# Use of symmetry inside the diagonal groups of the attention stage: block order, partial-width score and weight steps, inner mirror passes and their counters

A Trainium2 kernel in raw Bass, reviewed for correctness before it was run.

## The reference

~~~python
import numpy as np
import jax
import jax.numpy as jnp
def _softmax(x, axis=-1):
    return jax.nn.softmax(x, axis=axis)
def _gelu(x):
    return jax.nn.gelu(x, approximate=True)
def _silu(x):
    return jax.nn.silu(x)
def _sigmoid(x):
    return jax.nn.sigmoid(x)
def _layernorm(x, axis=-1, eps=1e-05):
    m = jnp.mean(x, axis=axis, keepdims=True)
    v = jnp.var(x, axis=axis, keepdims=True)
    return (x - m) / jnp.sqrt(v + eps)
def _scatter_add(tgt, idx, src, axis=0):
    return tgt.at[idx].add(src)
def _segment_sum(src, seg, n):
    return jax.ops.segment_sum(src, seg, n)
kernel_name = 'mk_adj_preln_d4_adj_r2_7409bd'
def setup_inputs(seed: int=0):
    np.random.seed(seed)
    _w = jnp.asarray
    def _rec_inputs():
        import jax
        import jax.numpy as jnp
        _gk = jax.random.key(seed)
        x = -0.0002928 + 1 * jax.random.normal(jax.random.fold_in(_gk, 1), (4096, 256), jnp.float32)
        _w = (1.0 + jnp.arange(4096, dtype=jnp.float32)) ** (-0.5)
        _w = _w / _w.mean()
        _pij = jnp.clip(0.00195312 * _w[:, None] * _w[None, :], 0.0, 1.0)
        _a = jax.random.uniform(jax.random.fold_in(_gk, 2), (4096, 4096)) < _pij
        _a = jnp.logical_or(_a, jnp.eye(4096, dtype=bool))
        _af = _a.astype(jnp.float32)
        adj = _af
        return (x, adj)
    x, adj = _rec_inputs()
    def _L0_gnn_setup():
        import jax, jax.numpy as jnp
        import numpy as np
        N = 4096
        F_IN = 256
        F_OUT = 256
        DENSITY = 0.01
        key = jax.random.key(seed)
        k_x, k_adj, k_w, k_b = jax.random.split(key, 4)
        input_features = jax.random.normal(k_x, (N, F_IN), dtype=jnp.float32)
        adj = (jax.random.uniform(k_adj, (N, N)) < DENSITY).astype(jnp.float32)
        idx = jnp.arange(N)
        adj = adj.at[idx, idx].set(1.0)
        W = jax.random.normal(k_w, (F_IN, F_OUT), dtype=jnp.float32) / np.sqrt(F_IN)
        b = jax.random.normal(k_b, (F_OUT,), dtype=jnp.float32) * 0.01
        return {'input_features': input_features, 'adj': adj, 'W': W, 'b': b}
    _L0_gnn_all = _L0_gnn_setup()
    _L0_gnn_in = {k: v for k, v in _L0_gnn_all.items() if k in ('W', 'b')}
    del _L0_gnn_all
    def _L1_gnn_setup():
        import jax, jax.numpy as jnp
        import numpy as np
        N = 4096
        IN_F = 256
        OUT_F = 256
        key = jax.random.key(seed)
        k_x, k_adj, k_w = jax.random.split(key, 3)
        x = jax.random.normal(k_x, (N, IN_F), dtype=jnp.float32)
        adj = jax.random.uniform(k_adj, (N, N), dtype=jnp.float32)
        stdv = 1.0 / np.sqrt(OUT_F)
        weight = jax.random.uniform(k_w, (IN_F, OUT_F), dtype=jnp.float32, minval=-stdv, maxval=stdv)
        return {'x': x, 'adj': adj, 'weight': weight}
    _L1_gnn_all = _L1_gnn_setup()
    _L1_gnn_in = {k: v for k, v in _L1_gnn_all.items() if k in ('weight',)}
    del _L1_gnn_all
    def _L2_gnn_setup():
        import jax, jax.numpy as jnp
        import numpy as np
        N = 4096
        DIN = 256
        DOUT = 256
        TAU = 1.0
        EPS = 1e-08
        NORM_EPS = 1e-08
        key = jax.random.key(seed)
        k1, k2, k3 = jax.random.split(key, 3)
        x = jax.random.normal(k1, (N, DIN), dtype=jnp.float32)
        adj = jax.random.uniform(k2, (N, N), dtype=jnp.float32)
        limit = float(np.sqrt(6.0 / (DIN + DOUT)))
        weight = jax.random.uniform(k3, (DIN, DOUT), dtype=jnp.float32, minval=-limit, maxval=limit)
        bias = jnp.zeros((DOUT,), dtype=jnp.float32)
        return {'x': x, 'adj': adj, 'weight': weight, 'bias': bias}
    _L2_gnn_all = _L2_gnn_setup()
    _L2_gnn_in = {k: v for k, v in _L2_gnn_all.items() if k in ('weight', 'bias')}
    del _L2_gnn_all
    def _L3_gnn_setup():
        import jax, jax.numpy as jnp
        import numpy as np
        N = 4096
        D = 256
        EPS = 1e-12
        key = jax.random.key(seed)
        k1, k2 = jax.random.split(key)
        cur = jax.random.normal(k1, (N, D), dtype=jnp.float32)
        incidence_m = jax.random.normal(k2, (N, N), dtype=jnp.float32)
        return {'cur': cur, 'incidence_m': incidence_m}
    _L3_gnn_all = _L3_gnn_setup()
    _L3_gnn_in = {k: v for k, v in _L3_gnn_all.items() if k in ()}
    del _L3_gnn_all
    return {'x': x, 'adj': adj, 'L0_gnn_W': _L0_gnn_in['W'], 'L0_gnn_b': _L0_gnn_in['b'], 'L1_gnn_weight': _L1_gnn_in['weight'], 'L2_gnn_weight': _L2_gnn_in['weight'], 'L2_gnn_bias': _L2_gnn_in['bias']}
def reference(x, adj, L0_gnn_W, L0_gnn_b, L1_gnn_weight, L2_gnn_weight, L2_gnn_bias):
    import jax
    import jax.numpy as jnp
    def _L0_gnn_ref(input_features, adj, W, b):
        import jax, jax.numpy as jnp
        import numpy as np
        N = 4096
        F_IN = 256
        F_OUT = 256
        DENSITY = 0.01
        A = (adj != 0).astype(input_features.dtype)
        hidden = input_features @ W + b
        deg = jnp.sum(A, axis=0)
        return A @ hidden / deg[:, None]
    def _L1_gnn_ref(x, adj, weight):
        import jax, jax.numpy as jnp
        import numpy as np
        N = 4096
        IN_F = 256
        OUT_F = 256
        n = adj.shape[0]
        adj_hat = adj + jnp.eye(n, dtype=adj.dtype)
        rowsum = adj_hat.sum(axis=1)
        d_inv_sqrt = jnp.power(rowsum, -0.5)
        d_inv_sqrt = jnp.where(jnp.isinf(d_inv_sqrt), 0.0, d_inv_sqrt)
        adj_norm = adj_hat * d_inv_sqrt[:, None] * d_inv_sqrt[None, :]
        support = x @ weight
        out = adj_norm @ support
        return jax.nn.relu(out)
    def _L2_gnn_ref(x, adj, weight, bias):
        import jax, jax.numpy as jnp
        import numpy as np
        N = 4096
        DIN = 256
        DOUT = 256
        TAU = 1.0
        EPS = 1e-08
        NORM_EPS = 1e-08
        h = x @ weight
        norm = jnp.linalg.norm(h, axis=1, keepdims=True)
        h_norm = h / jnp.maximum(norm, NORM_EPS)
        sim = h_norm @ h_norm.T
        attn_logits = sim / TAU + jnp.log(adj + EPS)
        attn = jax.nn.softmax(attn_logits, axis=1)
        out = attn @ h + bias
        return out
    def _L3_gnn_ref(cur, incidence_m):
        import jax, jax.numpy as jnp
        import numpy as np
        N = 4096
        D = 256
        EPS = 1e-12
        mask = incidence_m > 0
        head = jax.lax.stop_gradient(mask.astype(incidence_m.dtype))
        head = head / jnp.maximum(jnp.sqrt(jnp.sum(head * head, axis=-1, keepdims=True)), EPS)
        inc = incidence_m + head
        edge_fea = inc @ cur
        edge_degree = jnp.sum(inc, axis=-1, keepdims=True)
        return edge_fea / edge_degree
    h = jnp.maximum(_layernorm(x, axis=-1), 0.0)
    x = x + _L0_gnn_ref(h, adj, L0_gnn_W, L0_gnn_b)
    h = jnp.maximum(_layernorm(x, axis=-1), 0.0)
    x = x + _L1_gnn_ref(h, adj, L1_gnn_weight)
    h = jnp.maximum(_layernorm(x, axis=-1), 0.0)
    x = x + _L2_gnn_ref(h, adj, L2_gnn_weight, L2_gnn_bias)
    h = jnp.maximum(_layernorm(x, axis=-1), 0.0)
    x = x + _L3_gnn_ref(h, adj)
    return x
_drawn_inputs = setup_inputs
def setup_inputs(seed=0):
    import zlib
    import numpy as np
    out = dict(_drawn_inputs(seed))
    spreads = {'L2_gnn_bias': (0.0, 0.1)}
    factors = {'L0_gnn_b': 5.966}
    for name, (base, spread) in spreads.items():
        noise = np.random.default_rng([zlib.crc32(name.encode()), seed]).standard_normal(out[name].shape)
        drawn = base * np.exp(spread * noise) if base else spread * noise
        out[name] = jnp.asarray(drawn.astype(out[name].dtype))
    for name, factor in factors.items():
        out[name] = (out[name] * factor).astype(out[name].dtype)
    return out
~~~

## The kernel before

This version passed the check below.

Parts that the change does not touch are left out, as marked.

~~~python
import concourse.bass as bass
from concourse import mybir
from contextlib import ExitStack
P = 128
F32 = mybir.dt.float32
F16 = mybir.dt.float16
BF16 = mybir.dt.bfloat16
F8 = mybir.dt.float8e4
U8 = mybir.dt.uint8
I32 = mybir.dt.int32
ALU = mybir.AluOpType
ACT = mybir.ActivationFunctionType
AX = mybir.AxisListType
RMAX = bass.bass_isa.ReduceOp.max
LN_EPS = 1e-5
ATTN_EPS = 1e-8
NORM_EPS = 1e-8
HEAD_EPS = 1e-12
PSC = 2.0 ** 13
GSC = 2.0 ** 10
VSC = 16.0
EXPONENT_BITS = 0x7F800000
EDGE = 1.875
EDGE_BITS = 63.0
SEMS = """w_loaded w12_loaded b_loaded bias_loaded wmax_part wmax_all p2_clamped p2_masked p2_inv thr_step scaled_w wsc_ready
# ... lines 26 to 34 left out
piece_done3 acc_done3 epi_done3 out_stored_a out_stored_b""".split()
def since(eng, sem, count):
    if count > 0:
        eng.wait_ge(sem, count)
def gnn_kernel(nc, x, adj, w0, b0, w1, w2, bias2, out):
    N, D = x.shape
    NB = N // P
    C = D // P
    GB = 4
    NG = NB // GB
    GW = GB * P
    QW = N // 4
# ... lines 47 to 50 left out
    at_dram = nc.dram_tensor("at_dram", (NG, P, NB * GW), F8, kind="Internal").ap()
    at_t = at_dram.rearrange("g p (t c) -> g p t c", c=GW)
    with ExitStack() as ctx:
        def sb(name, shape, dt):
            return ctx.enter_context(nc.sbuf_tensor(name, shape, dt))
        sem = {n: ctx.enter_context(nc.semaphore(n)) for n in SEMS}
        x_loaded = [ctx.enter_context(nc.semaphore(f"x_loaded{i}")) for i in range(4)]
        half_loaded = [ctx.enter_context(nc.semaphore(f"half_loaded{i}")) for i in range(4)]
        at_stored = [ctx.enter_context(nc.semaphore(f"at_stored{i}")) for i in range(4)]
        a1_loaded = [ctx.enter_context(nc.semaphore(f"a1_loaded{i}")) for i in range(7)]
        c1_loaded = [ctx.enter_context(nc.semaphore(f"c1_loaded{i}")) for i in range(3)]
        c2_loaded = [ctx.enter_context(nc.semaphore(f"c2_loaded{i}")) for i in range(3)]
        a3_loaded = [ctx.enter_context(nc.semaphore(f"a3_loaded{i}")) for i in range(8)]
# ... lines 64 to 152 left out
        ps = ctx.enter_context(nc.psum_tensor("ps", [P, 8, 512], F32))
        NH = 2 * NB
        STEPS0 = NB + 4
        AHEAD0 = 6
        DSUMS = 2
        ASUMS = NB - 4 * DSUMS
# ... lines 159 to 180 left out
        def piece_count(q, r):
            return 2 * r + q + 1 if q < 2 else 4 * q + r + 1
        FIRST_LATE = NB - GB
        late_at = {"project1": {0: 28, 1: 29, 2: 30, 9: 31}, "transposes2": {2: 28, 3: 29, 6: 30, 11: 31},
                   "project2": {3: 28, 4: 29, 8: 30, 12: 31}, "transposes_n": {0: 27, 5: 28, 7: 29, 10: 30, 14: 31}}
        def ht_of(i):
            return ht[i % 2] if i < FIRST_LATE else ht_late[i % 2]
        late_banks = {}
        for n in range(NB):
            bank = 6
            for kind in ("transposes_n", "transposes2", "project2", "project1"):
                if n in late_at[kind]:
                    late_banks[kind, late_at[kind][n]] = bank
                    bank = 13 - bank
        def bank_1(i):
            return late_banks.get(("project1", i), 4)
        def bank_t(i):
            return late_banks.get(("transposes2", i), 5)
        def bank_2(i):
            return late_banks.get(("project2", i), 6)
        def bank_n(i):
            return late_banks.get(("transposes_n", i), 7)
        def s32_of(i):
            return s32[i % 2] if i < FIRST_LATE - 1 else s32_late[i % 2]
        pairs = [(g, t) for g in range(NG) for t in range(g, NG)]
        mirror_pairs = [p for p in pairs if p[0] != p[1]]
        order = [(g, j) for g in range(NG) for j in range(g * GB, NB)]
        NS = len(order)
        mirrored = [j >= (g + 1) * GB for g, j in order]
        n_mirrored = [sum(mirrored[:n]) for n in range(NS + 1)]
        opens = [n for n in range(NS) if order[n][1] == order[n][0] * GB] + [NS]
        def chunk_of(n):
            g, j = order[n]
            return pairs.index((g, j // GB))
        def mirror_chunk_of(n):
            g, j = order[n]
            return mirror_pairs.index((g, j // GB))
        TAIL = 15
        def tail_at(n):
            g = order[n][0]
            length, a = NB - g * GB, n - opens[g]
            per = 1 if length > TAIL else 2 if length > GB else 3
            return range(a * per, min(TAIL, (a + 1) * per)) if g > 0 else range(0)
        def load_half(eng, h, quadrants):
            for a in quadrants:
                src = adj_q[h // 2, a, :, 2 * (h % 2):2 * (h % 2) + 2, :]
# ... lines 227 to 239 left out
        def _(sp):
            wv = [wl.rearrange("(c p) d -> p c d", p=P) for wl in (w0, w1, w2)]
            sp.dma_start(w[:, 0, :, :], wv[0]).then_inc(sem["w_loaded"], 16)
            sp.dma_start(bias_bc, b0.partition_broadcast(P)).then_inc(sem["b_loaded"], 16)
            load_x(sp, 0, (0, 2, 1, 3))
            load_half(sp, 0, (0, 2, 1, 3))
# ... lines 246 to 270 left out
            for k in range(4 * (NG - 2)):
# ... lines 272 to 275 left out
                if k >= 4:
                    sp.wait_ge(sem["z_piece"], before[k] if k < 7 else piece_count(2 + (k - 7) // 4, (k - 7) % 4))
                sp.dma_start(slot1[k % 7], at_t[g, :, 8 * r:8 * r + 8, :]).then_inc(a1_loaded[k % 7], 16)
            def load_chunk(c):
                g, t = pairs[c]
                if c >= 3:
                    sp.wait_ge(sem["p1_done"], GB * (c - 2))
                sp.dma_start(chunk1[c % 3], at_t[g, :, t * GB:(t + 1) * GB, :]).then_inc(c1_loaded[c % 3], 16)
            def load_mirror_chunk(c):
                g, t = mirror_pairs[c]
                if c >= 3:
                    sp.wait_ge(sem["p2_done"], GB * (c - 2))
                sp.dma_start(chunk2[c % 3], at_t[t, :, g * GB:(g + 1) * GB, :]).then_inc(c2_loaded[c % 3], 16)
            sp.wait_ge(sem["z_piece"], piece_count(7, 1))
            load_chunk(0)
# ... lines 291 to 307 left out
            sp.dma_start(slot3[1], at_t[0, :, 8:16, :]).then_inc(a3_loaded[1], 16)
            sp.wait_ge(sem["p2_done"], n_mirrored[NS])
            sp.dma_start(slot3[2], at_t[0, :, 16:24, :]).then_inc(a3_loaded[2], 16)
            sp.wait_ge(sem["p1_done"], NS - GB)
            sp.dma_start(slot3[3], at_t[0, :, 24:32, :]).then_inc(a3_loaded[3], 16)
            sp.wait_ge(sem["p1_done"], NS)
            sp.wait_ge(sem["t_done"], n_mirrored[NS])
            for k in range(4, 6):
                sp.dma_start(slot3[k], at_t[1, :, 8 * (k - 4):8 * (k - 3), :]).then_inc(a3_loaded[k], 16)
            sp.wait_ge(sem["lo1_done"], NS)
            sp.wait_ge(sem["pv2_done"], n_mirrored[NS])
            for k in range(6, 8):
                sp.dma_start(slot3[k], at_t[1, :, 8 * (k - 4):8 * (k - 3), :]).then_inc(a3_loaded[k], 16)
# ... lines 321 to 335 left out
        def _(pool):
# ... lines 337 to 347 left out
            first_rstd(0)
            pool.memset(val_hi0[:, :, D:D + 1], 1.0).then_inc(sem["ones_set"], 1)
            first_rstd(1)
            pool.memset(one, 1.0).then_inc(sem["one_set"], 1)
# ... lines 352 to 357 left out
            pool.wait_ge(sem["ident_zero"], 3)
            nc.gpsimd.tensor_copy(ident_8[:, :], ident_t, saturate=False).then_inc(sem["ident_8"], 1)
            for i in range(3, NG):
                first_rstd(i)
# ... lines 362 to 370 left out
            def add_identity(q):
# ... lines 372 to 379 left out
                for b in range(GB):
                    t = g * GB + b
                    a = at[2 + q][:, t, :] if q < 2 else slot1[k % 7][:, t % 8, :]
                    nc.gpsimd.tensor_tensor(a[:, b * P:(b + 1) * P], a[:, b * P:(b + 1) * P], ident_8[:, :],
                                            ALU.add, saturate=False).then_inc(sem["ident_added"], 1)
            pool.wait_ge(sem["one_set"], 1)
            pool.wait_ge(sem["deg_zero"], 1)
# ... lines 387 to 435 left out
        def _(dve):
# ... lines 437 to 473 left out
            dve.wait_ge(sem["p2_inv"], 1)
            nc.vector.tensor_scalar(wsc, p2i[:, 0:1], VSC, None, ALU.mult).then_inc(sem["wsc_ready"], 1)
            for t in range(GB, AHEAD0):
                stats0(t)
# ... lines 478 to 494 left out
            def column_sums(g, i, width):
                dve.wait_ge(sem["tr_done"], 16 * g + (16 if width == GW else 12))
                if g >= 2:
                    dve.wait_ge(sem["deg_added"], g - 1)
                nc.vector.tensor_reduce(part[g % 2][:, 4 * i:4 * i + 4], at_bits[g % 4][:, 4 * i:4 * i + 4, 0:width],
                                        AX.X, ALU.add).then_inc(sem["dsum_done"], 1)
            def saved0(k):
# ... lines 502 to 507 left out
                nc.vector.scalar_tensor_tensor(y0[:, k, :], bias_bc, ps[:, k % 8, D:D + 1], ps[:, k % 8, 0:D],
                                               ALU.mult, ALU.add)
                nc.vector.tensor_scalar(row[:, k:k + 1], ps[:, k % 8, D:D + 1], 1.0 / EDGE, None, ALU.mult).then_inc(sem["y_saved"], 1)
            for s in range(STEPS0):
                if s + AHEAD0 < NB:
# ... lines 513 to 522 left out
            for l in (1, 2):
                nc.vector.tensor_reduce(wpart[:, l + 1:l + 2], w[:, l, :, :], AX.XY, ALU.max,
                                        apply_absolute_value=True).then_inc(sem["wmax_part"], 1)
            nc.vector.tensor_scalar(bias_bc, bias_bc, p2i[:, 0:1], VSC, ALU.mult, ALU.mult).then_inc(sem["scaled_w"], 1)
            for k in range(2):
                saved0(k)
# ... lines 529 to 538 left out
            dve.wait_ge(sem["p2_inv"], 2)
            nc.vector.tensor_scalar(thr, p2i[:, 2:3], NORM_EPS * VSC, None, ALU.mult).then_inc(sem["thr_step"], 1)
            dve.wait_ge(sem["thr_step"], 1)
            nc.vector.tensor_tensor(thr, thr, thr, ALU.mult).then_inc(sem["thr_step"], 1)
# ... lines 543 to 559 left out
            dve.wait_ge(sem["tr_done"], 4 * NB)
            nc.vector.tensor_reduce(last_sum, at_bits[3][:, :, 3 * P:GW], AX.X, ALU.add).then_inc(sem["deg_step"], 1)
            for k in range(NB - 6, NB - 1):
                saved0(k)
# ... lines 564 to 572 left out
            dve.wait_ge(sem["f0_ready"], 1)
            nc.vector.tensor_scalar(f0, f0, p2[:, 0:1], EDGE_BITS / EDGE / VSC, ALU.mult, ALU.mult).then_inc(sem["f0_ready"], 1)
            dve.wait_ge(sem["f0_ready"], 2)
            def stats1(i):
# ... lines 577 to 619 left out
            dve.wait_ge(sem["dinv_ready"], NG)
            nc.vector.tensor_scalar(s1, dinv, p2[:, 1:2], 2.0 / EDGE / VSC, ALU.mult, ALU.mult).then_inc(sem["s1_ready"], 1)
            dve.wait_ge(sem["r3_ready"], 1)
            nc.vector.tensor_scalar(f3, f3, 1.0, None, ALU.add).then_inc(sem["f3_a"], 1)
# ... lines 624 to 627 left out
            dve.wait_ge(sem["f3_c"], 1)
            nc.vector.scalar_tensor_tensor(f3, f3, 1.0 / EDGE / VSC, tmp, ALU.mult, ALU.mult).then_inc(sem["f3_ready"], 1)
            def z_low(q):
                for c in range(C):
# ... lines 632 to 634 left out
            def hnt_low(i):
                k = tiles1[i]
                dve.wait_ge(sem["hnhi_ready"], i + 1)
                nc.vector.tensor_tensor(hnt[:, 1, :, k * P:(k + 1) * P], ps[:, bank_n(i), 0:D].rearrange("p (c i) -> p c i", c=C),
                                        hnt[:, 0, :, k * P:(k + 1) * P], ALU.subtract).then_inc(sem["hnt_ready"], 1)
            def residual2(i):
                k, u = tiles1[i], i % 2
# ... lines 642 to 654 left out
            def values2(i):
                k, u = tiles1[i], i % 2
                dve.wait_ge(sem["s2_ready"], i + 1)
                nc.vector.tensor_copy(val_hi0[:, k, 0:D], s32_of(i)).then_inc(sem["hi2_ready"], 1)
                dve.wait_ge(sem["sumsq_ready"], i + 1)
                nc.vector.tensor_tensor(ssm[u], ss[u], thr, ALU.max).then_inc(sem["ss_clamped"], 1)
                dve.wait_ge(sem["hi2_ready"], i + 1)
                nc.vector.tensor_tensor(val_lo0[:, k, :], s32_of(i), val_hi0[:, k, 0:D], ALU.subtract).then_inc(sem["val2_ready"], 1)
            def unit_rows(i):
                dve.wait_ge(sem["inv_ready"], i + 1)
                dve.wait_ge(sem["val2_ready"], i + 1)
                nc.vector.tensor_scalar(s32_of(i), s32_of(i), inv[i % 2], VSC, ALU.mult, ALU.mult).then_inc(sem["hn_ready"], 1)
            dve.wait_ge(sem["thr_step"], 2)
            z_low(0)
# ... lines 669 to 672 left out
                        z_low(q)
                residual2(i)
                if i > 0:
                    hnt_low(i - 1)
                normalize2(i)
                values2(i)
                unit_rows(i)
            z_low(NG - 1)
            def weights(n):
                c, r = chunk_of(n), order[n][1] % GB
                if r == 0:
                    dve.wait_ge(c1_loaded[c % 3], 16 * (c // 3 + 1))
                if n >= 2:
                    dve.wait_ge(sem["lo1_done"], n - 1)
                dve.wait_ge(sem["exp_done"], n + 1)
                nc.vector.scalar_tensor_tensor(p1[n % 2], chunk1[c % 3][:, r, :], EDGE * ATTN_EPS, e_t[n % 3],
                                               ALU.add, ALU.mult).then_inc(sem["p1_done"], 1)
            def weights_low(n):
                dve.wait_ge(sem["hi1_done"], n + 1)
                nc.vector.scalar_tensor_tensor(lo1[n % 2], p1[n % 2], PSC, hi1[n % 2],
                                               ALU.mult, ALU.subtract).then_inc(sem["lo1_done"], 1)
            def mirror_weights(n):
                m, c, r = n_mirrored[n], mirror_chunk_of(n), order[n][1] % GB
                if r == 0:
                    dve.wait_ge(c2_loaded[c % 3], 16 * (c // 3 + 1))
                if m >= 2:
                    dve.wait_ge(sem["lo2_done"], m - 1)
                dve.wait_ge(sem["t_done"], m + 1)
                nc.vector.scalar_tensor_tensor(p2t[m % 2].rearrange("p (b i) -> p b i", i=P),
                                               chunk2[c % 3][:, :, r * P:(r + 1) * P], EDGE * ATTN_EPS,
                                               ps[:, 6, :].rearrange("p (b i) -> p b i", i=P),
                                               ALU.add, ALU.mult).then_inc(sem["p2_done"], 1)
            def mirror_low(n):
                m = n_mirrored[n]
                dve.wait_ge(sem["hi2_done"], m + 1)
                nc.vector.scalar_tensor_tensor(lo2[m % 2], p2t[m % 2], PSC, hi2[m % 2],
                                               ALU.mult, ALU.subtract).then_inc(sem["lo2_done"], 1)
            def add_mirror(n):
                (g, j), m = order[n], n_mirrored[n]
                dve.wait_ge(sem["pv2_done"], m + 1)
                if g == 0:
                    nc.vector.tensor_copy(acc[:, j, :], ps[:, 7, 0:D + 1]).then_inc(sem["acc_added"], 1)
                else:
                    dve.wait_ge(sem["acc_added"], m - NB + (g + 1) * GB)
                    nc.vector.tensor_tensor(acc[:, j, :], acc[:, j, :], ps[:, 7, 0:D + 1], ALU.add).then_inc(sem["acc_added"], 1)
            def group_sum(g, b):
                k = g * GB + b
                dve.wait_ge(sem["pv1_done"], opens[g + 1])
                if g == 0:
                    nc.vector.tensor_copy(acc[:, k, :], ps[:, b, 0:D + 1]).then_inc(sem["group_out"], 1)
                else:
                    dve.wait_ge(sem["acc_added"], n_mirrored[opens[g]])
                    nc.vector.tensor_tensor(acc[:, k, :], acc[:, k, :], ps[:, b, 0:D + 1], ALU.add).then_inc(sem["group_out"], 1)
            def group_tail(g, i):
                b, u = (i - 1) % GB, g % 2
                k = g * GB + b
                if i == 0:
                    dve.wait_ge(sem["group_out"], (g + 1) * GB)
                    since(dve, sem["x3_done"], g * GB)
                    nc.vector.reciprocal(rden, acc[:, g * GB:(g + 1) * GB, D]).then_inc(sem["rden_ready"], 1)
                    dve.wait_ge(sem["rden_ready"], g + 1)
                    nc.vector.tensor_scalar(rsc, rden, p2[:, 2:3], 1.0 / VSC, ALU.mult, ALU.mult).then_inc(sem["rsc_ready"], 1)
                elif i <= 4:
                    dve.wait_ge(sem["rsc_ready"], g + 1)
                    dve.wait_ge(sem["x_biased"], NB)
                    nc.vector.scalar_tensor_tensor(xs[:, k, :], acc[:, k, 0:D], rsc[:, b:b + 1], xs[:, k, :],
                                                   ALU.mult, ALU.add).then_inc(sem["x3_done"], 1)
                elif i <= 8:
                    dve.wait_ge(sem["x3_done"], k + 1)
                    since(dve, sem["aggr3_done"], k - 1)
                    nc.vector.bn_stats(bn[b % 2], xs[:, k, :]).then_inc(sem["bn3_done"], 1)
                    dve.wait_ge(sem["bn3_done"], k + 1)
                    since(dve, sem["h3_done"], (g - 1) * GB)
                    nc.vector.bn_aggr(mv4[u][:, b, :], bn[b % 2]).then_inc(sem["aggr3_done"], 1)
                elif i == 9:
                    dve.wait_ge(sem["aggr3_done"], (g + 1) * GB)
                    nc.vector.tensor_scalar(ve4[u], mv4[u][:, :, 1], 1.0 / VSC ** 2, LN_EPS / VSC ** 2,
                                            ALU.mult, ALU.add).then_inc(sem["var3_ready"], 1)
                elif i == 10:
                    dve.wait_ge(sem["rstd3_ready"], g + 1)
                    nc.vector.scalar_tensor_tensor(nm4[u], mv4[u][:, :, 0], -1.0, rstd4[u],
                                                   ALU.mult, ALU.mult).then_inc(sem["nm3_ready"], 1)
                else:
                    b = i - 11
                    k = g * GB + b
                    dve.wait_ge(sem["hi3_done"], k + 1)
                    nc.vector.tensor_tensor(g_lo[:, k, :], xn[b % 2], g_hi[:, k, :],
                                            ALU.subtract).then_inc(sem["lo3_done"], 1)
            weights(0)
            weights_low(0)
            for n in range(NS):
                if n + 1 < NS:
                    weights(n + 1)
                if mirrored[n]:
                    mirror_low(n)
                if n + 1 < NS:
                    weights_low(n + 1)
                if n > 0 and mirrored[n - 1]:
                    add_mirror(n - 1)
                if n in late_at["transposes_n"]:
                    hnt_low(late_at["transposes_n"][n])
                if n - 1 in late_at["project1"]:
                    normalize2(late_at["project1"][n - 1])
                if n - 1 in late_at["project2"]:
                    unit_rows(late_at["project2"][n - 1])
                if n in late_at["project2"]:
                    values2(late_at["project2"][n])
                if n in late_at["project1"]:
                    residual2(late_at["project1"][n])
                if n + 1 in opens:
                    for b in range(GB):
                        group_sum(order[n][0], b)
                for i in tail_at(n):
                    group_tail(order[n][0] - 1, i)
                if n + 1 < NS and mirrored[n + 1]:
                    mirror_weights(n + 1)
            for i in range(tail_at(NS - 1)[-1] + 1, TAIL):
                group_tail(NG - 2, i)
            for i in range(TAIL):
# ... lines 792 to 798 left out
        def _(act):
            def column_sum(g, t, width):
                act.wait_ge(sem["tr_done"], 16 * g + (16 if width == GW else 12))
                if g >= 2:
                    act.wait_ge(sem["deg_added"], g - 1)
# ... lines 804 to 807 left out
            for s in range(STEPS0 + 1):
                if s < NB:
# ... lines 810 to 812 left out
                    nc.scalar.activation(xn[s % 2], xs[:, s, :], ACT.Relu, bias=nm4[i % 2][:, b:b + 1],
                                         scale=rd4[i % 2][:, b:b + 1]).then_inc(sem["h0_done"], 1)
                if 1 <= s < NB + 1:
                    t = s - 1
                    act.wait_ge(sem["tp0_done"], t + 1)
                    since(act, sem["o0_done"], t - 1)
                    nc.scalar.activation(ht[t % 2], ps[:, 4 + t % 2, 0:D], ACT.Copy).then_inc(sem["ht0_ready"], 1)
                if 2 <= s < NB + 2:
                    t = s - 2
# ... lines 822 to 824 left out
                    nc.scalar.activation(val_hi0[:, t, 0:D], ps[:, 6 + t % 2, 0:D], ACT.Copy,
                                         scale=wsc).then_inc(sem["hi0_done"], 1)
                if 17 <= s < 33:
                    column_sum(0, 8 + s - 17, GW)
# ... lines 829 to 831 left out
            for h in range(16, NH):
                if h == 20:
                    act.wait_ge(sem["scaled_w"], 3)
                    act.wait_ge(sem["o0_done"], NB)
                    nc.scalar.activation(w1_hi, w[:, 1, :, :], ACT.Copy).then_inc(sem["w1_high"], 1)
                g, i = h // 8 - 1, h % 8
                for t in range(8 + 3 * i, 11 + 3 * i):
# ... lines 839 to 841 left out
            for i, (t0, n) in enumerate(batches1):
                act.wait_ge(sem["nm1_ready"], i + 1)
                for b in range(n):
                    t = t0 + b
                    since(act, sem["g_ready"], t - 3)
                    nc.scalar.activation(h1[t % 4], xs[:, t, :], ACT.Relu, bias=nm4[i % 2][:, b:b + 1],
                                         scale=rd4[i % 2][:, b:b + 1]).then_inc(sem["h1_done"], 1)
                    act.wait_ge(sem["h1_done"], t + 1)
                    nc.scalar.activation(g_hi[:, t, :], h1[t % 4], ACT.Copy).then_inc(sem["hi1_ready"], 1)
            def z_high(q):
                for c in range(C):
# ... lines 853 to 855 left out
                    nc.scalar.activation(z_hi[q % 2][c], ps[:, 2 * (q % 2) + c, :], ACT.Copy,
                                         scale=0.5 / GSC).then_inc(sem["zhi_done"], 1)
            def hnt_high(i):
                k = tiles1[i]
                act.wait_ge(sem["tn_done"], i + 1)
                nc.scalar.activation(hnt[:, 0, :, k * P:(k + 1) * P], ps[:, bank_n(i), 0:D].rearrange("p (c i) -> p c i", c=C),
                                     ACT.Copy).then_inc(sem["hnhi_ready"], 1)
            act.wait_ge(sem["s1_ready"], 1)
            def relu_out1(i):
                act.wait_ge(sem["o1_done"], i + 1)
                since(act, sem["tp2_done"], i - 1)
                nc.scalar.activation(xn[i % 2], ps[:, bank_1(i), 0:D], ACT.Relu,
                                     scale=s1[:, tiles1[i]:tiles1[i] + 1]).then_inc(sem["relu1"], 1)
            def relu_rows2(i):
                act.wait_ge(sem["tp2_done"], i + 1)
                since(act, sem["o2_done"], i - 1)
                nc.scalar.activation(ht_of(i), ps[:, bank_t(i), 0:D], ACT.Relu).then_inc(sem["ht2_ready"], 1)
            def copy_out2(i):
                act.wait_ge(sem["o2_done"], i + 1)
                since(act, sem["tn_done"], i - 1)
                nc.scalar.activation(s32_of(i), ps[:, bank_2(i), 0:D], ACT.Copy).then_inc(sem["s2_ready"], 1)
                act.wait_ge(sem["s2_ready"], i + 1)
                nc.scalar.activation(ps[:, bank_2(i), 0:D], ps[:, bank_2(i), 0:D], ACT.Square,
# ... lines 879 to 882 left out
                for q in range(2, NG - 1):
                    if first_after[q] == i:
                        z_high(q)
                relu_out1(i)
                if i > 0:
                    hnt_high(i - 1)
                relu_rows2(i)
                copy_out2(i)
            z_high(NG - 1)
            def exps(n):
                act.wait_ge(sem["s_done"], n + 1)
                if n >= 3:
                    act.wait_ge(sem["p1_done"], n - 2)
                    if mirrored[n - 3]:
                        act.wait_ge(sem["t_done"], n_mirrored[n - 3] + 1)
                nc.scalar.activation(e_t[n % 3], ps[:, 4 + n % 2, :], ACT.Exp, scale=1.0 / VSC ** 2).then_inc(sem["exp_done"], 1)
            def weights_high(n):
                act.wait_ge(sem["p1_done"], n + 1)
                since(act, sem["pv1_done"], n - 1)
                nc.scalar.activation(hi1[n % 2], p1[n % 2], ACT.Copy, scale=PSC).then_inc(sem["hi1_done"], 1)
            def mirror_high(n):
                m = n_mirrored[n]
                act.wait_ge(sem["p2_done"], m + 1)
                since(act, sem["pv2_done"], m - 1)
                nc.scalar.activation(hi2[m % 2], p2t[m % 2], ACT.Copy, scale=PSC).then_inc(sem["hi2_done"], 1)
            def next_values(k):
                g, b = k // GB, k % GB
                act.wait_ge(sem["nm3_ready"], g + 1)
                since(act, sem["lo3_done"], k - 1)
                nc.scalar.activation(xn[k % 2], xs[:, k, :], ACT.Relu, bias=nm4[g % 2][:, b:b + 1],
                                     scale=rstd4[g % 2][:, b:b + 1]).then_inc(sem["h3_done"], 1)
                act.wait_ge(sem["h3_done"], k + 1)
                nc.scalar.activation(g_hi[:, k, :], xn[k % 2], ACT.Copy).then_inc(sem["hi3_done"], 1)
            exps(0)
            weights_high(0)
            exps(1)
            for n in range(NS):
                if n + 1 < NS:
                    weights_high(n + 1)
                if n in late_at["transposes_n"]:
# ... lines 923 to 927 left out
                if n in late_at["project1"]:
                    relu_out1(late_at["project1"][n])
                if n + 2 < NS:
                    exps(n + 2)
                for i in tail_at(n):
                    if 10 <= i < 14:
                        next_values((order[n][0] - 1) * GB + i - 10)
                if n + 1 < NS and mirrored[n + 1]:
                    mirror_high(n + 1)
# ... lines 937 to 948 left out
        def _(pe):
# ... lines 950 to 1005 left out
            def bank_free(n):
                if n is not None:
                    for kind, done in (("project1", "relu1"), ("transposes2", "ht2_ready"),
                                       ("project2", "val2_ready"), ("transposes_n", "hnt_ready")):
                        past = [i for m, i in late_at[kind].items() if m < n]
                        pe.wait_ge(sem[done], past[-1] + 1 if past else FIRST_LATE - (kind == "transposes_n"))
                    since(pe, sem["p2_done"], n_mirrored[n + 1])
            def project1(i, n=None):
# ... lines 1014 to 1049 left out
            for T in range(NT1):
# ... lines 1051 to 1059 left out
                for i in range(FIRST_LATE):
# ... lines 1061 to 1064 left out
                    if T == starts[i] + 3:
                        transposes2(i)
                    if T == starts[i] + 5:
                        project2(i)
            def block_sum(bank, lhs, v, t, start, stop):
                hi, lo, n = (g_hi, g_lo, D) if v else (val_hi0, val_lo0, D + 1)
                nc.tensor.matmul(ps[:, bank, 0:n], lhs, hi[:, t, 0:n], start=start, stop=False)
                return nc.tensor.matmul(ps[:, bank, 0:D], lhs, lo[:, t, :], start=False, stop=stop)
            position = {k: i for i, k in enumerate(tiles1)}
            def scores(n):
                g, j = order[n]
                since(pe, sem["exp_done"], n - 1)
                if g == 0:
                    pe.wait_ge(sem["hnt_ready"], max(position[t] for t in [j] + list(range(GB))) + 1)
                passes = [(0, 0), (0, 1), (1, 0)]
                for c in range(C):
                    for a, b in passes:
                        last = nc.tensor.matmul(ps[:, 4 + n % 2, :], hnt[:, a, c, j * P:(j + 1) * P],
                                                hnt[:, b, c, g * GW:(g + 1) * GW],
                                                start=(c == 0 and (a, b) == (0, 0)),
                                                stop=(c == C - 1 and (a, b) == (1, 0)))
                last.then_inc(sem["s_done"], 1)
            def weighted(n):
                g, j = order[n]
                pe.wait_ge(sem["lo1_done"], n + 1)
                if g == 0:
                    pe.wait_ge(sem["val2_ready"], position[j] + 1)
                if n == 0:
                    pe.wait_ge(sem["zlo_done"], C * NG)
                for b in range(GB):
                    if j == g * GB and g > 0:
                        pe.wait_ge(sem["group_out"], (g - 1) * GB + b + 1)
                    block_sum(b, hi1[n % 2][:, b * P:(b + 1) * P], 0, j, j == g * GB, False)
                    last = nc.tensor.matmul(ps[:, b, 0:D + 1], lo1[n % 2][:, b * P:(b + 1) * P], val_hi0[:, j, 0:D + 1],
                                            start=False, stop=(j == NB - 1))
                last.then_inc(sem["pv1_done"], 1)
            def late_evicted(n):
                if n <= max(late_at["transposes_n"]) + 1:
                    for kind, done in (("project1", "relu1"), ("transposes2", "ht2_ready"),
                                       ("project2", "val2_ready"), ("transposes_n", "hnt_ready")):
                        past = [i for m, i in late_at[kind].items() if m < n]
                        pe.wait_ge(sem[done], past[-1] + 1 if past else FIRST_LATE - 1)
            def mirror(n):
                m = n_mirrored[n]
                pe.wait_ge(sem["exp_done"], n + 1)
                since(pe, sem["p2_done"], m)
                late_evicted(n)
                for b in range(GB):
                    last = nc.tensor.transpose(ps[:, 6, b * P:(b + 1) * P], e_t[n % 3][:, b * P:(b + 1) * P], ident_f[:, :])
                last.then_inc(sem["t_done"], 1)
            def mirror_weighted(n):
                g, m = order[n][0], n_mirrored[n]
                pe.wait_ge(sem["lo2_done"], m + 1)
                since(pe, sem["acc_added"], m)
                late_evicted(n)
                for b in range(GB):
                    block_sum(7, hi2[m % 2][:, b * P:(b + 1) * P], 0, g * GB + b, b == 0, False)
                    last = nc.tensor.matmul(ps[:, 7, 0:D + 1], lo2[m % 2][:, b * P:(b + 1) * P], val_hi0[:, g * GB + b, 0:D + 1],
                                            start=False, stop=(b == GB - 1))
                last.then_inc(sem["pv2_done"], 1)
            scores(0)
            scores(1)
            for n in range(NS):
                if n in late_at["transposes_n"]:
                    transposes_n(late_at["transposes_n"][n], n)
                if n in late_at["transposes2"]:
                    transposes2(late_at["transposes2"][n], n)
                if n in late_at["project2"]:
                    project2(late_at["project2"][n], n)
                if n in late_at["project1"]:
                    project1(late_at["project1"][n], n)
                if n + 2 < NS:
                    scores(n + 2)
                weighted(n)
                if n + 1 < NS and mirrored[n + 1]:
                    mirror(n + 1)
                if mirrored[n]:
                    mirror_weighted(n)
            def layer3(g, b, t):
                k = 4 * g + t // 8
                last = block_sum(4 * (1 - g % 2) + b, slot3[k % 8][:, t % 8, b * P:(b + 1) * P], 1, t, t == 0, t == NB - 1)
                if t == NB - 1:
                    last.then_inc(sem["acc_done3"], 1)
                return last
            pe.wait_ge(sem["exp_done"], NS)
            pe.wait_ge(sem["p2_done"], n_mirrored[NS])
            pe.wait_ge(sem["acc_added"], n_mirrored[NS])
            for g in range(NG):
                if g == 1:
                    pe.wait_ge(sem["group_out"], NB)
                if g >= 2:
                    pe.wait_ge(sem["epi_done3"], (g - 1) * GB)
                for r in range(4):
                    k = 4 * g + r
                    pe.wait_ge(a3_loaded[k % 8], 16 * (k // 8 + 1))
                    if r < 3:
                        for t in range(8 * r, 8 * r + 8):
                            if g == 0:
                                pe.wait_ge(sem["lo3_done"], t + 1)
                            for b in range(GB):
                                last = layer3(g, b, t)
                        last.then_inc(sem["piece_done3"], 1)
                    else:
                        for b in range(GB):
                            for t in range(8 * r, 8 * r + 8):
# ... lines 1170 to 1172 left out
_INS = ['x', 'adj', 'L0_gnn_W', 'L0_gnn_b', 'L1_gnn_weight', 'L2_gnn_weight', 'L2_gnn_bias']
def kernel(**inputs):
# ... lines 1175 to 1180 left out
    for name in _INS:
        a = _np.ascontiguousarray(inputs[name])
        arrays[f"in_{name}"] = a
        args.append(nc.dram_tensor(f"in_{name}", a.shape, _mybir.dt.from_np(a.dtype), kind="ExternalInput").ap())
    out = nc.dram_tensor("out", inputs["x"].shape, _mybir.dt.float32, kind="ExternalOutput").ap()
# ... lines 1186 to 1189 left out
~~~

## The change

The similarity matrix is symmetric, and the kernel already reuses each off-diagonal score tile by transposing it for the mirrored rows. The change extends this to the diagonal 4x4 block groups of every group after the first: only blocks on or above the diagonal are scored and exponentiated, and the strictly upper ones are transposed and added straight into the open PSUM bank of their row block. Inner mirrors share the existing mirror pipeline, take their adjacency from the diagonal chunk already in `chunk1`, and are kept apart from the outer ones by `n_outer`. The aim is less TensorE and ScalarE work per diagonal group.

~~~diff
--- before.py
+++ after.py
@@ -203,12 +203,20 @@
         def s32_of(i):
             return s32[i % 2] if i < FIRST_LATE - 1 else s32_late[i % 2]
         pairs = [(g, t) for g in range(NG) for t in range(g, NG)]
         mirror_pairs = [p for p in pairs if p[0] != p[1]]
-        order = [(g, j) for g in range(NG) for j in range(g * GB, NB)]
+        order = [(g, g * GB + j) for g in range(NG) for j in (0, 3, 1, 2) + tuple(range(GB, NB - g * GB))]
         NS = len(order)
-        mirrored = [j >= (g + 1) * GB for g, j in order]
+        outer = [j >= (g + 1) * GB for g, j in order]
+        inner = [g > 0 and j < (g + 1) * GB and j % GB < GB - 1 for g, j in order]
+        mirrored = [a or b for a, b in zip(outer, inner)]
         n_mirrored = [sum(mirrored[:n]) for n in range(NS + 1)]
+        n_outer = [sum(outer[:n]) for n in range(NS + 1)]
+        def first_block(n):
+            g, j = order[n]
+            return 0 if outer[n] or g == 0 else j % GB
+        def mirror_blocks(n):
+            return range(GB) if outer[n] else range(order[n][1] % GB + 1, GB)
         opens = [n for n in range(NS) if order[n][1] == order[n][0] * GB] + [NS]
         def chunk_of(n):
             g, j = order[n]
             return pairs.index((g, j // GB))
@@ -684,45 +692,57 @@
                     dve.wait_ge(c1_loaded[c % 3], 16 * (c // 3 + 1))
                 if n >= 2:
                     dve.wait_ge(sem["lo1_done"], n - 1)
                 dve.wait_ge(sem["exp_done"], n + 1)
-                nc.vector.scalar_tensor_tensor(p1[n % 2], chunk1[c % 3][:, r, :], EDGE * ATTN_EPS, e_t[n % 3],
+                k = first_block(n) * P
+                nc.vector.scalar_tensor_tensor(p1[n % 2][:, k:GW], chunk1[c % 3][:, r, k:GW], EDGE * ATTN_EPS, e_t[n % 3][:, k:GW],
                                                ALU.add, ALU.mult).then_inc(sem["p1_done"], 1)
             def weights_low(n):
                 dve.wait_ge(sem["hi1_done"], n + 1)
-                nc.vector.scalar_tensor_tensor(lo1[n % 2], p1[n % 2], PSC, hi1[n % 2],
+                k = first_block(n) * P
+                nc.vector.scalar_tensor_tensor(lo1[n % 2][:, k:GW], p1[n % 2][:, k:GW], PSC, hi1[n % 2][:, k:GW],
                                                ALU.mult, ALU.subtract).then_inc(sem["lo1_done"], 1)
             def mirror_weights(n):
-                m, c, r = n_mirrored[n], mirror_chunk_of(n), order[n][1] % GB
-                if r == 0:
-                    dve.wait_ge(c2_loaded[c % 3], 16 * (c // 3 + 1))
+                m, r = n_mirrored[n], order[n][1] % GB
+                if outer[n]:
+                    c = mirror_chunk_of(n)
+                    chunk = chunk2[c % 3]
+                    if r == 0:
+                        dve.wait_ge(c2_loaded[c % 3], 16 * (c // 3 + 1))
+                else:
+                    c = chunk_of(n)
+                    chunk = chunk1[c % 3]
+                    dve.wait_ge(c1_loaded[c % 3], 16 * (c // 3 + 1))
                 if m >= 2:
                     dve.wait_ge(sem["lo2_done"], m - 1)
                 dve.wait_ge(sem["t_done"], m + 1)
-                nc.vector.scalar_tensor_tensor(p2t[m % 2].rearrange("p (b i) -> p b i", i=P),
-                                               chunk2[c % 3][:, :, r * P:(r + 1) * P], EDGE * ATTN_EPS,
-                                               ps[:, 6, :].rearrange("p (b i) -> p b i", i=P),
+                b0 = mirror_blocks(n)[0]
+                nc.vector.scalar_tensor_tensor(p2t[m % 2][:, b0 * P:GW].rearrange("p (b i) -> p b i", i=P),
+                                               chunk[:, b0:GB, r * P:(r + 1) * P], EDGE * ATTN_EPS,
+                                               ps[:, 6, b0 * P:GW].rearrange("p (b i) -> p b i", i=P),
                                                ALU.add, ALU.mult).then_inc(sem["p2_done"], 1)
             def mirror_low(n):
-                m = n_mirrored[n]
+                m, k = n_mirrored[n], mirror_blocks(n)[0] * P
                 dve.wait_ge(sem["hi2_done"], m + 1)
-                nc.vector.scalar_tensor_tensor(lo2[m % 2], p2t[m % 2], PSC, hi2[m % 2],
+                nc.vector.scalar_tensor_tensor(lo2[m % 2][:, k:GW], p2t[m % 2][:, k:GW], PSC, hi2[m % 2][:, k:GW],
                                                ALU.mult, ALU.subtract).then_inc(sem["lo2_done"], 1)
             def add_mirror(n):
-                (g, j), m = order[n], n_mirrored[n]
-                dve.wait_ge(sem["pv2_done"], m + 1)
+                (g, j), m = order[n], n_outer[n]
+                dve.wait_ge(sem["pv2_done"], n_mirrored[n] + 1)
                 if g == 0:
                     nc.vector.tensor_copy(acc[:, j, :], ps[:, 7, 0:D + 1]).then_inc(sem["acc_added"], 1)
                 else:
                     dve.wait_ge(sem["acc_added"], m - NB + (g + 1) * GB)
                     nc.vector.tensor_tensor(acc[:, j, :], acc[:, j, :], ps[:, 7, 0:D + 1], ALU.add).then_inc(sem["acc_added"], 1)
             def group_sum(g, b):
                 k = g * GB + b
                 dve.wait_ge(sem["pv1_done"], opens[g + 1])
+                if g == NG - 1:
+                    dve.wait_ge(sem["pv2_done"], n_mirrored[NS])
                 if g == 0:
                     nc.vector.tensor_copy(acc[:, k, :], ps[:, b, 0:D + 1]).then_inc(sem["group_out"], 1)
                 else:
-                    dve.wait_ge(sem["acc_added"], n_mirrored[opens[g]])
+                    dve.wait_ge(sem["acc_added"], n_outer[opens[g]])
                     nc.vector.tensor_tensor(acc[:, k, :], acc[:, k, :], ps[:, b, 0:D + 1], ALU.add).then_inc(sem["group_out"], 1)
             def group_tail(g, i):
                 b, u = (i - 1) % GB, g % 2
                 k = g * GB + b
@@ -766,9 +786,9 @@
                 if mirrored[n]:
                     mirror_low(n)
                 if n + 1 < NS:
                     weights_low(n + 1)
-                if n > 0 and mirrored[n - 1]:
+                if n > 0 and outer[n - 1]:
                     add_mirror(n - 1)
                 if n in late_at["transposes_n"]:
                     hnt_low(late_at["transposes_n"][n])
                 if n - 1 in late_at["project1"]:
@@ -894,18 +914,21 @@
                 if n >= 3:
                     act.wait_ge(sem["p1_done"], n - 2)
                     if mirrored[n - 3]:
                         act.wait_ge(sem["t_done"], n_mirrored[n - 3] + 1)
-                nc.scalar.activation(e_t[n % 3], ps[:, 4 + n % 2, :], ACT.Exp, scale=1.0 / VSC ** 2).then_inc(sem["exp_done"], 1)
+                k = first_block(n) * P
+                nc.scalar.activation(e_t[n % 3][:, k:GW], ps[:, 4 + n % 2, k:GW], ACT.Exp, scale=1.0 / VSC ** 2).then_inc(sem["exp_done"], 1)
             def weights_high(n):
                 act.wait_ge(sem["p1_done"], n + 1)
                 since(act, sem["pv1_done"], n - 1)
-                nc.scalar.activation(hi1[n % 2], p1[n % 2], ACT.Copy, scale=PSC).then_inc(sem["hi1_done"], 1)
+                k = first_block(n) * P
+                nc.scalar.activation(hi1[n % 2][:, k:GW], p1[n % 2][:, k:GW], ACT.Copy, scale=PSC).then_inc(sem["hi1_done"], 1)
             def mirror_high(n):
                 m = n_mirrored[n]
                 act.wait_ge(sem["p2_done"], m + 1)
                 since(act, sem["pv2_done"], m - 1)
-                nc.scalar.activation(hi2[m % 2], p2t[m % 2], ACT.Copy, scale=PSC).then_inc(sem["hi2_done"], 1)
+                k = mirror_blocks(n)[0] * P
+                nc.scalar.activation(hi2[m % 2][:, k:GW], p2t[m % 2][:, k:GW], ACT.Copy, scale=PSC).then_inc(sem["hi2_done"], 1)
             def next_values(k):
                 g, b = k // GB, k % GB
                 act.wait_ge(sem["nm3_ready"], g + 1)
                 since(act, sem["lo3_done"], k - 1)
@@ -1076,12 +1099,13 @@
                 since(pe, sem["exp_done"], n - 1)
                 if g == 0:
                     pe.wait_ge(sem["hnt_ready"], max(position[t] for t in [j] + list(range(GB))) + 1)
                 passes = [(0, 0), (0, 1), (1, 0)]
+                k = first_block(n) * P
                 for c in range(C):
                     for a, b in passes:
-                        last = nc.tensor.matmul(ps[:, 4 + n % 2, :], hnt[:, a, c, j * P:(j + 1) * P],
-                                                hnt[:, b, c, g * GW:(g + 1) * GW],
+                        last = nc.tensor.matmul(ps[:, 4 + n % 2, k:GW], hnt[:, a, c, j * P:(j + 1) * P],
+                                                hnt[:, b, c, g * GW + k:(g + 1) * GW],
                                                 start=(c == 0 and (a, b) == (0, 0)),
                                                 stop=(c == C - 1 and (a, b) == (1, 0)))
                 last.then_inc(sem["s_done"], 1)
             def weighted(n):
@@ -1090,14 +1114,14 @@
                 if g == 0:
                     pe.wait_ge(sem["val2_ready"], position[j] + 1)
                 if n == 0:
                     pe.wait_ge(sem["zlo_done"], C * NG)
-                for b in range(GB):
+                for b in range(first_block(n), GB):
                     if j == g * GB and g > 0:
                         pe.wait_ge(sem["group_out"], (g - 1) * GB + b + 1)
                     block_sum(b, hi1[n % 2][:, b * P:(b + 1) * P], 0, j, j == g * GB, False)
                     last = nc.tensor.matmul(ps[:, b, 0:D + 1], lo1[n % 2][:, b * P:(b + 1) * P], val_hi0[:, j, 0:D + 1],
-                                            start=False, stop=(j == NB - 1))
+                                            start=False, stop=(j == NB - 1 if g < NG - 1 else n == NS - 1 and b == GB - 1))
                 last.then_inc(sem["pv1_done"], 1)
             def late_evicted(n):
                 if n <= max(late_at["transposes_n"]) + 1:
                     for kind, done in (("project1", "relu1"), ("transposes2", "ht2_ready"),
@@ -1108,20 +1132,22 @@
                 m = n_mirrored[n]
                 pe.wait_ge(sem["exp_done"], n + 1)
                 since(pe, sem["p2_done"], m)
                 late_evicted(n)
-                for b in range(GB):
+                for b in mirror_blocks(n):
                     last = nc.tensor.transpose(ps[:, 6, b * P:(b + 1) * P], e_t[n % 3][:, b * P:(b + 1) * P], ident_f[:, :])
                 last.then_inc(sem["t_done"], 1)
             def mirror_weighted(n):
-                g, m = order[n][0], n_mirrored[n]
+                (g, j), m = order[n], n_mirrored[n]
+                bank, blocks = (7, mirror_blocks(n)) if outer[n] else (j % GB, mirror_blocks(n))
                 pe.wait_ge(sem["lo2_done"], m + 1)
-                since(pe, sem["acc_added"], m)
-                late_evicted(n)
-                for b in range(GB):
-                    block_sum(7, hi2[m % 2][:, b * P:(b + 1) * P], 0, g * GB + b, b == 0, False)
-                    last = nc.tensor.matmul(ps[:, 7, 0:D + 1], lo2[m % 2][:, b * P:(b + 1) * P], val_hi0[:, g * GB + b, 0:D + 1],
-                                            start=False, stop=(b == GB - 1))
+                if outer[n]:
+                    since(pe, sem["acc_added"], n_outer[n])
+                    late_evicted(n)
+                for b in blocks:
+                    block_sum(bank, hi2[m % 2][:, b * P:(b + 1) * P], 0, g * GB + b, outer[n] and b == 0, False)
+                    last = nc.tensor.matmul(ps[:, bank, 0:D + 1], lo2[m % 2][:, b * P:(b + 1) * P], val_hi0[:, g * GB + b, 0:D + 1],
+                                            start=False, stop=(b == GB - 1 and (outer[n] or g == NG - 1)))
                 last.then_inc(sem["pv2_done"], 1)
             scores(0)
             scores(1)
             for n in range(NS):
@@ -1147,9 +1173,9 @@
                     last.then_inc(sem["acc_done3"], 1)
                 return last
             pe.wait_ge(sem["exp_done"], NS)
             pe.wait_ge(sem["p2_done"], n_mirrored[NS])
-            pe.wait_ge(sem["acc_added"], n_mirrored[NS])
+            pe.wait_ge(sem["acc_added"], n_outer[NS])
             for g in range(NG):
                 if g == 1:
                     pe.wait_ge(sem["group_out"], NB)
                 if g >= 2:
~~~

## The check

The check is the build for the chip, then a run in the instruction-level simulator with its race detector on. The run must end, and the outputs must be finite and agree with the reference within bounds. The ways it can end:

A. it passes
B. a data race: two accesses to the same memory (SBUF, PSUM or DRAM) that nothing orders, a PSUM bank conflict among them
C. a semaphore race: a wait that different increments can meet, or an increment or clear that is not ordered with a wait and can change what the wait sees
D. deadlock or hang: instructions wait on each other for ever, whether the build finds the cycle, the simulator stops, or the run times out
E. NaN or inf turns up in an output or on the way
F. wrong values: finite, but they differ from the reference by more than the check allows
G. a read of memory that was never written or still holds another tile's data, or an access out of bounds
H. the build refuses the kernel: no space, an operand or instruction that the hardware rules do not allow, or a check of the builder such as low-precision accumulation
I. the chip stops the program with an error

## The review, before the run

**Counts.** NB=32, GB=4, NG=8, NS=144. There are 112 outer mirrors and 21 inner ones (three in each of groups 1 to 7), so `n_mirrored[NS]` is 133. `p2_done`, `t_done`, `hi2_done`, `lo2_done` and `pv2_done` now count both kinds; `acc_added` counts only outer ones. Every wait on the first five must be restated.

**chunk2 reuse (SP writes, DVE reads).** `load_mirror_chunk` is unchanged: `sp.wait_ge(sem["p2_done"], GB * (c - 2))`. That was exact when four increments meant one mirror chunk.
- Mirror chunk 7 is pair (1,2), n=36..39. After 28 outer and 3 inner increments, its reads raise `p2_done` to 32..35.
- Load 10 reuses `chunk2[1]` but waits only for 32, one read out of four.
- If SP issues `load_chunk(12)` first, `p1_done >= 40` covers `weights(39)`, but `mirror_weights(39)` follows that on DVE and still reads the slot.
- The deficit is 3g, so it grows to 18 by group 6.

**chunk1 reuse (SP writes, DVE reads).** Inner `mirror_weights` is a new, later reader: `chunk = chunk1[c % 3]`. The release is still `sp.wait_ge(sem["p1_done"], GB * (c - 2))`, which counts only `weights`.
- Diagonal chunk 8 holds n=32..35. In order 0,3,1,2 its last entry, n=35, is offset 2 and is mirrored.
- `load_chunk(11)` overwrites `chunk1[2]` at `p1_done >= 36`, which `weights(35)` meets.
- DVE then runs `mirror_low(34)`, `weights_low(35)` and only then `mirror_weights(35)`, which reads `chunk1[2][:, 3:4, 2*P:3*P]`.
- The reader's wait for 48 on `c1_loaded[2]` orders it after the old load, not before the new one.
- The mirror loads ahead of `load_chunk(11)` wait for at most 28 on `p2_done`, while this read is number 31.
- The same happens for the diagonal chunks of groups 2 to 5.

The order of loads in the omitted SP lines could hide one of the two, but hardly both. These two load gates deserve the least trust.

**Checked and found safe**
- `e_t`: `exps` waits for `p1_done` and, when `mirrored[n - 3]`, for `t_done`, inner mirrors included.
- `p1`, `hi1`, `lo1`, `p2t`, `hi2`, `lo2`: two-deep indices by n or m, with matching `n_mirrored` counts.
- Bank 6: `mirror` waits `p2_done >= m`. Bank 7: outer only, guarded by `acc_added >= n_outer[n]`, with `add_mirror` called on `outer`.
- Banks 0 to 3: offset 0 opens all four with start after `group_out`. Inner mirrors follow `weighted(n)` in PE order with start False. The last weighted step orders `group_sum` for g<7, and group 7 also waits for all of `pv2_done`.
- Stop flags in group 7: banks 0, 1 and 2 close in their inner mirrors at b=3, and bank 3 closes in `weighted(NS-1)`.
- Arithmetic: row block r gets direct terms from j<=r and mirrored terms from b>r; the diagonal block is counted once. `at_t[g, :, g*GB+b, r*P:]` is the right adjacency for row block r.
- Partial widths: every consumer starts at the producer's `first_block` or `mirror_blocks`, so no stale or unwritten block is read.
- Group 0 keeps n>=4 as mirrored, so the late-tile bank counts do not move.
- Deadlock: at a group boundary `group_sum` needs `weighted(n0-1)`, which needs only earlier DVE steps. `mirror_weights(n0)` needs the transposes issued in that PE step. No cycle was found, and the SP waits are too weak rather than too strong.
- `slot3` reuse waits for full totals of `p2_done`, `t_done` and `pv2_done`.

The wrong bytes could also spoil values, but the race detector should report the unordered DMA write against the DVE read first.

Chances: A 6%, B 86%, C 1%, D 2%, E 0.5%, F 3%, G 0.5%, H 1%, I 0%.

Forecast: B

## The result

The version failed with a data race.

~~~text
RaceCondition: Single-core race (core 0)
READ(ring) without proper synchronization with prior op WRITE(ring) that updates c1_loaded2 to 64, but this READ only waited on c1_loaded2 >= 48. The prior op is SDMA packets on HWDGE queue of SP (qSPDynamicHW) engines 0,1,2,3,4,5,6,7,8,9,10,11,12,13,14,15 (#355 on engine 0).
Prior Instruction I-515 :  SP DMACopy wait:S[p1_done]>=36 out=[dt.float8e4@ring_set+4096:[[65536, 128], [1, 2048]]] in=[dt.float8e4@at_dram_set+2105344:[[16384, 128], [1, 2048]]] queue=qSPDynamicHW mode=Copy oob_is_err=True cce_op=AluOpType.bypass single_packet=False ant_dge_precooked=True  update:S[c1_loaded2]+=16
Current Instruction I-3271 : DVE TensorScalarPtr wait:S[t_done]>=31 out=[dt.float32@ring_set+7552:[[16384, 128], [1, 128]]] in=[dt.float8e4@ring_set+5888:[[65536, 128], [1, 128]], 0.00000001875, dt.float32@ps_set+3456:[[4096, 128], [1, 128]]] op0=AluOpType.add reverse0=False op1=AluOpType.mult reverse1=False apply_transpose=False is_tensor_scalar_addr=False is_scalar_tensor_tensor=True is_tensor_tensor_scan=False negate_second_output=False  update:S[p2_done]++1
~~~

## The repair

A later version passed the same check. Against the failing version:

~~~diff
--- before.py
+++ after.py
@@ -282,23 +282,26 @@
                     sp.wait_ge(at_stored[2], 128)
                     sp.wait_ge(at_stored[3], 128)
                 if k >= 4:
                     sp.wait_ge(sem["z_piece"], before[k] if k < 7 else piece_count(2 + (k - 7) // 4, (k - 7) % 4))
                 sp.dma_start(slot1[k % 7], at_t[g, :, 8 * r:8 * r + 8, :]).then_inc(a1_loaded[k % 7], 16)
             def load_chunk(c):
                 g, t = pairs[c]
                 if c >= 3:
                     sp.wait_ge(sem["p1_done"], GB * (c - 2))
+                    if 0 < pairs[c - 3][0] == pairs[c - 3][1]:
+                        sp.wait_ge(sem["p2_done"], n_mirrored[GB * (c - 2)])
                 sp.dma_start(chunk1[c % 3], at_t[g, :, t * GB:(t + 1) * GB, :]).then_inc(c1_loaded[c % 3], 16)
             def load_mirror_chunk(c):
                 g, t = mirror_pairs[c]
                 if c >= 3:
-                    sp.wait_ge(sem["p2_done"], GB * (c - 2))
+                    h, u = mirror_pairs[c - 3]
+                    sp.wait_ge(sem["p2_done"], n_mirrored[order.index((h, u * GB + GB - 1))] + 1)
                 sp.dma_start(chunk2[c % 3], at_t[t, :, g * GB:(g + 1) * GB, :]).then_inc(c2_loaded[c % 3], 16)
             sp.wait_ge(sem["z_piece"], piece_count(7, 1))
             load_chunk(0)
             load_chunk(1)
             sp.wait_ge(sem["z_piece"], piece_count(7, 2))
             load_chunk(2)
             load_mirror_chunk(0)
             load_mirror_chunk(1)
             load_mirror_chunk(2)
~~~

## Which parts matter

Each of these was run through the same check:

- only the part of the repair at lines 291 to 291 (from `sp.dma_start(chunk1[c % 3], at_t[g, :, t * GB:(t + 1) * GB, :]).then_i`) of the failing version: failed with a data race, as before
- only the part of the repair at lines 295 to 295 (from `sp.wait_ge(sem["p2_done"], GB * (c - 2))`) of the failing version: failed with a data race, as before

## Why

The change gives two circular SBUF buffers on the SP load path later or differently numbered readers, and leaves their release waits as they were.

**The race the tool reports: `chunk1`.** `load_chunk(c)` reuses a slot after `sp.wait_ge(sem["p1_done"], GB * (c - 2))`. Before the change `weights` was the only reader of `chunk1` in the printed code, so that count was exact. Now an inner `mirror_weights(n)` also reads it, through `chunk = chunk1[c % 3]`, and signals `p2_done`, which `load_chunk` never waits for.

The message fixes the trip.
- Group 0 gives 28 mirrored entries. Group 1 opens at n=32 with offsets 0, 3, 1, 2, of which 0, 1 and 2 are mirrored. The reader waits for `t_done` >= 31, so m=30, which is n=35, offset 2.
- Its source is `ring_set+5888`, 1792 bytes past the slot start of 4096. That is 3*512 + 256: block 3, columns from 2*P, as `chunk[:, b0:GB, r * P:(r + 1) * P]` gives for b0=3 and r=2.
- The writer waits for `p1_done` >= 36 and raises `c1_loaded2` to 64. That is `load_chunk(11)`, the fourth load into `chunk1[2]`. The reader waits for 48, the load of chunk 8, pair (1,1).

`weights(35)` makes `p1_done` 36. It runs first in DVE trip n=34. `mirror_low(34)`, `weights_low(35)`, `group_tail(0, 2)` and only then `mirror_weights(35)` follow. In that gap SP may overwrite the slot. The reader's wait for 48 orders it after its own data's arrival, and nothing orders it before the next load. The earlier inner reads of chunk 8 (n=32 and n=34) precede `weights(35)` on DVE, so only the last one is exposed. Diagonal chunks 15, 21, 26 and 30 have the same pattern.

**The second race: `chunk2`.** `load_mirror_chunk` waits for `p2_done` >= `GB * (c - 2)`, but that semaphore now counts inner mirrors too. Load 10 displaces mirror chunk 7, n=36..39. Its reads raise `p2_done` to 32, 33, 34 and 35, yet the wait is 32.

**The repair.** The wait added to `load_chunk` applies when the displaced chunk is diagonal with g > 0. For c=11 it asks for `n_mirrored[36]` = 31, which is exactly the completion of `mirror_weights(35)`. The changed wait in `load_mirror_chunk` finds the last entry of the displaced chunk. For c=10 that is n=39, `n_mirrored[39] + 1` = 35. Both make the write wait for its last reader, so they cure the races rather than hide them. Raising the reader's wait to 64 would at best make it read another chunk's bytes.

Each part alone still failed with a data race, so both parts of the repair are needed. The messages of those two runs are not printed. By the arithmetic, the first part alone leaves the `chunk2` race, and the second alone leaves the `chunk1` race shown. The result is case B.

The evidence does not settle whether wrong bytes were actually read in the failing run, nor which mirror load trips first once `chunk1` is fixed.

## On a chip

It can do harm on a chip: the DMA for chunk 11 can land in `chunk1[2]` before VectorE has read chunk 8's block, so a wrong adjacency block would enter the weights, with nothing in the code to report it. This rests on the code and on the Trainium skill's page "DMA: Bandwidth & Descriptors", by which the only semaphore wait is the issuing sequencer's before dispatch. Whether the timing brings it about on a chip was not run.

## The review in hindsight

The forecast was right, and the decisive step was asking, for each reader added to `chunk1`, which semaphore releases the slot. The line "`load_chunk(11)` overwrites `chunk1[2]` at `p1_done >= 36`, which `weights(35)` meets" names the writer, the slot and the `p1_done` count of the tool's message, and the two lines after it name the reader, `mirror_weights(35)`, and its wait for 48. The review also found the stale `p2_done` count on `chunk2`, and the runs of the parts show that this second gate had to change too.

There is one slip: "The deficit is 3g, so it grows to 18 by group 6". What matters is the group of the displaced chunk. The last mirror load is c=27, which displaces mirror chunk 24, pair (4,7), so the deficit stops at 12: the wait is for 100 where 112 is needed. `mirror_pairs` has 28 entries, which shows this.

## What to carry to other kernels

When a change adds a reader to a buffer that a DMA refills, find the refill's release wait and check that it covers the new reader's completion; a wait on an older reader's semaphore need not. The reader's own wait on the load semaphore only orders it after the data's arrival. When a semaphore starts to count a second kind of event, recompute every wait on it, on engines the change does not touch as well. Here two release waits were stale, one of each kind, and repairing either one alone still failed.
